# Expert-phase row gathers moved one block further ahead: extra pad columns in the slot table, an early gather of block 2, and shifted pick, gather and table waits

A Trainium2 kernel in raw Bass, reviewed for correctness before it was run.

## The reference

~~~python
import numpy as np
import jax
import jax.numpy as jnp
def _softmax(x, axis=-1):
    return jax.nn.softmax(x, axis=axis)
def _gelu(x):
    return jax.nn.gelu(x, approximate=True)
def _silu(x):
    return jax.nn.silu(x)
def _sigmoid(x):
    return jax.nn.sigmoid(x)
def _layernorm(x, axis=-1, eps=1e-05):
    m = jnp.mean(x, axis=axis, keepdims=True)
    v = jnp.var(x, axis=axis, keepdims=True)
    return (x - m) / jnp.sqrt(v + eps)
def _scatter_add(tgt, idx, src, axis=0):
    return tgt.at[idx].add(src)
def _segment_sum(src, seg, n):
    return jax.ops.segment_sum(src, seg, n)
kernel_name = 'mk_seq_postln_d1_jaxref_r4_32d902'
def setup_inputs(seed: int=0):
    np.random.seed(seed)
    _w = jnp.asarray
    def _L0_attn_setup():
        import jax, jax.numpy as jnp
        import numpy as np
        B, N, D_IN, D_OUT, HEADS = (4, 1024, 256, 256, 16)
        D_HEAD = D_OUT // HEADS
        key = jax.random.key(seed)
        ks = jax.random.split(key, 5)
        x = jax.random.normal(ks[0], (B, N, D_IN), dtype=jnp.float32)
        s_in = 1.0 / np.sqrt(D_IN)
        s_out = 1.0 / np.sqrt(D_OUT)
        Wq = jax.random.normal(ks[1], (D_IN, D_OUT), dtype=jnp.float32) * s_in
        Wk = jax.random.normal(ks[2], (D_IN, D_OUT), dtype=jnp.float32) * s_in
        Wv = jax.random.normal(ks[3], (D_IN, D_OUT), dtype=jnp.float32) * s_in
        Wo = jax.random.normal(ks[4], (D_OUT, D_OUT), dtype=jnp.float32) * s_out
        bo = jnp.zeros((D_OUT,), dtype=jnp.float32)
        return {'x': x, 'Wq': Wq, 'Wk': Wk, 'Wv': Wv, 'Wo': Wo, 'bo': bo}
    _L0_attn_in = _L0_attn_setup()
    def _L0_ffn_setup():
        import jax, jax.numpy as jnp
        import numpy as np
        TOP_K = 2
        CAP_FACTOR = 1.25
        def _gelu(x):
            return 0.5 * x * (1.0 + jnp.tanh(jnp.sqrt(2.0 / jnp.pi) * (x + 0.044715 * x ** 3)))
        key = jax.random.key(seed)
        ks = jax.random.split(key, 6)
        B, S, D, F, E = (4, 512, 256, 1024, 8)
        return {'hidden_states': jax.random.normal(ks[0], (B, S, D), dtype=jnp.float32), 'wr': jax.random.normal(ks[1], (E, D), dtype=jnp.float32) * 0.02, 'w1': jax.random.normal(ks[2], (E, D, F), dtype=jnp.float32) * 0.02, 'b1': jnp.zeros((E, F), dtype=jnp.float32), 'w2': jax.random.normal(ks[3], (E, F, D), dtype=jnp.float32) * 0.02, 'b2': jnp.zeros((E, D), dtype=jnp.float32)}
    _L0_ffn_in = _L0_ffn_setup()
    _d = {'L0_attn_x': _L0_attn_in['x'], 'L0_attn_Wq': _L0_attn_in['Wq'], 'L0_attn_Wk': _L0_attn_in['Wk'], 'L0_attn_Wv': _L0_attn_in['Wv'], 'L0_attn_Wo': _L0_attn_in['Wo'], 'L0_attn_bo': _L0_attn_in['bo'], 'L0_ffn_wr': _L0_ffn_in['wr'], 'L0_ffn_w1': _L0_ffn_in['w1'], 'L0_ffn_b1': _L0_ffn_in['b1'], 'L0_ffn_w2': _L0_ffn_in['w2'], 'L0_ffn_b2': _L0_ffn_in['b2']}
    _x0 = _d['L0_attn_x']
    _d['L0_attn_x'] = jax.random.normal(jax.random.fold_in(jax.random.key(seed), 1), (16, 1024, 256), dtype=_x0.dtype)
    del _x0
    return _d
def reference(L0_attn_x, L0_attn_Wq, L0_attn_Wk, L0_attn_Wv, L0_attn_Wo, L0_attn_bo, L0_ffn_wr, L0_ffn_w1, L0_ffn_b1, L0_ffn_w2, L0_ffn_b2):
    def _L0_attn_ref(x, Wq, Wk, Wv, Wo, bo):
        import jax, jax.numpy as jnp
        import numpy as np
        B, N, D_IN, D_OUT, HEADS = (4, 1024, 256, 256, 16)
        D_HEAD = D_OUT // HEADS
        q = jax.nn.softmax(jnp.einsum('bni,io->bno', x, Wq), axis=-1)
        k = jax.nn.softmax(jnp.einsum('bni,io->bno', x, Wk), axis=-2)
        v = jnp.einsum('bni,io->bno', x, Wv)
        scale = 1.0 / np.sqrt(D_HEAD).astype(np.float32)
        ctx = jnp.einsum('bnd,bne->bde', k, v) * scale
        y = jnp.einsum('bnd,bde->bne', q, ctx) / jnp.float32(D_OUT)
        return jnp.einsum('bnd,de->bne', y, Wo) + bo
    def _L0_ffn_ref(hidden_states, wr, w1, b1, w2, b2):
        import jax, jax.numpy as jnp
        import numpy as np
        TOP_K = 2
        CAP_FACTOR = 1.25
        def _gelu(x):
            return 0.5 * x * (1.0 + jnp.tanh(jnp.sqrt(2.0 / jnp.pi) * (x + 0.044715 * x ** 3)))
        B, S, D = hidden_states.shape
        E = wr.shape[0]
        x = hidden_states.reshape(-1, D)
        T = x.shape[0]
        logits = x @ wr.T
        vals, idx = jax.lax.top_k(logits, TOP_K)
        sparse = jnp.full((T, E), -jnp.inf, dtype=logits.dtype)
        sparse = sparse.at[jnp.arange(T)[:, None], idx].set(vals)
        gating = jax.nn.softmax(sparse, axis=-1)
        cap = max(8, int(max(1, T * TOP_K // E) * CAP_FACTOR))
        mask = (idx[:, :, None] == jnp.arange(E)).any(axis=1)
        pos = jnp.cumsum(mask.astype(jnp.int32), axis=0) - 1
        keep = mask & (pos < cap)
        slot = jnp.where(keep, pos, cap)
        e_grid = jnp.broadcast_to(jnp.arange(E)[None, :], (T, E))
        t_grid = jnp.broadcast_to(jnp.arange(T)[:, None], (T, E))
        dispatch = jnp.full((E, cap + 1), T, dtype=jnp.int32)
        dispatch = dispatch.at[e_grid, slot].set(t_grid)[:, :cap]
        x_pad = jnp.concatenate([x, jnp.zeros((1, D), x.dtype)], axis=0)
        g_pad = jnp.concatenate([gating, jnp.zeros((1, E), gating.dtype)], axis=0)
        xg = x_pad[dispatch]
        h = _gelu(jnp.einsum('ecd,edf->ecf', xg, w1) + b1[:, None, :])
        y = jnp.einsum('ecf,efd->ecd', h, w2) + b2[:, None, :]
        g = g_pad[dispatch, jnp.arange(E)[:, None]]
        wy = y * g[..., None]
        out = jax.ops.segment_sum(wy.reshape(-1, D), dispatch.reshape(-1), num_segments=T + 1)[:T]
        return out.reshape(B, S, D)
    x = L0_attn_x
    x = _layernorm(x + _L0_attn_ref(x, L0_attn_Wq, L0_attn_Wk, L0_attn_Wv, L0_attn_Wo, L0_attn_bo), axis=-1)
    x = _layernorm(x + _L0_ffn_ref(x, L0_ffn_wr, L0_ffn_w1, L0_ffn_b1, L0_ffn_w2, L0_ffn_b2), axis=-1)
    return x
_drawn_inputs = setup_inputs
def setup_inputs(seed=0):
    import zlib
    import numpy as np
    out = dict(_drawn_inputs(seed))
    spreads = {'L0_attn_bo': (0.0, 0.1), 'L0_ffn_b1': (0.0, 0.306), 'L0_ffn_b2': (0.0, 0.1)}
    factors = {'L0_attn_Wq': 8.0, 'L0_attn_Wk': 8.0, 'L0_attn_Wv': 8.0, 'L0_attn_Wo': 8.0}
    for name, (base, spread) in spreads.items():
        noise = np.random.default_rng([zlib.crc32(name.encode()), seed]).standard_normal(out[name].shape)
        drawn = base * np.exp(spread * noise) if base else spread * noise
        out[name] = jnp.asarray(drawn.astype(out[name].dtype))
    for name, factor in factors.items():
        out[name] = (out[name] * factor).astype(out[name].dtype)
    return out
~~~

## The kernel before

This version passed the check below.

Parts that the change does not touch are left out, as marked.

~~~python
import numpy as np
import concourse.bass as bass
from concourse import mybir
from contextlib import ExitStack
def build(nc, x, x_t, wq, wk, wv_t, wo, wo_t, bo, bo_t, wr_t, w1, b1_t, w2, b2, out):
    F = mybir.dt.float32
    R = mybir.dt.float32r
    I = mybir.dt.int32
    ALU = mybir.AluOpType
    ACT = mybir.ActivationFunctionType
    X = mybir.AxisListType.X
    NB, N, D = x.shape
    E, _, FF = w1.shape
    P = 128
    T = NB * N
    TILES = N // P
    PAIRS = TILES // 2
    DK = D // P
    FT = FF // P
    CAP = max(8, int(T * 2 // E * 1.25))
    BLK = 256
    UNITS = 4
    BT = BLK // P
    MINI = 4
    CLOSED = NB - 3
    TCOLS = MINI * BT + E * CAP // P + 2 * BT
    SLOTS = TCOLS * P
    EC = CAP // P
    BLOCKS = CAP // BLK
    HEADS = 16
    CTX_SCALE = 1.0 / float(np.sqrt(D // HEADS)) / D
    EPS = 1e-5
    DROPPED = float(2 ** 23)
    assert FT == 2 * UNITS and CAP % BLK == 0 and NB % 2 == 0 and E % 2 == 0 and TILES == 8 and DK == 2 and FT == 8
    x_rows = x.rearrange("b (p t) d -> b p (t d)", t=TILES)
    xt_rows = x_t.rearrange("b (k p) n -> b p k n", p=P)
    x1_dram = nc.dram_tensor("x1_rows", (T + BLK, D), F, kind="Internal").ap()
    EW = 4
    table_dram = nc.dram_tensor("slot_table", (SLOTS, EW), I, kind="Internal").ap()
    stage_dram = nc.dram_tensor("stage", ((E * BLOCKS + 2) * BLK, D), F, kind="Internal").ap()
    x1_store = x1_dram[0:T, :].rearrange("(b p t) d -> b p (t d)", p=P, t=TILES)
    out_dram = out.rearrange("b n d -> (b n) d")
    out_store = out.rearrange("b (p t) d -> b p (t d)", t=TILES)
    table_rows = table_dram.rearrange("(p c) w -> p (c w)", p=P)
    outer = ExitStack()
    with outer:
        def sem(name):
            return outer.enter_context(nc.semaphore(name))
        def sems(name, n):
            return [sem(f"{name}{i}") for i in range(n)]
        apart = sem("apart")
        def wait_apart(eng, which, value):
            eng.wait_ge(which, value)
            eng.sem_inc(apart, 1)
        def keep(name, shape, dt=F):
            return outer.enter_context(nc.sbuf_tensor(name, shape, dt))
        ident = keep("ident", [P, P])
        keep("ahead", [P, 16])
        w_raw = keep("w_raw", [P, 2 * DK * FF])
        w_hi = [keep("w_hi0", [P, 2 * DK * FF], R), None]
        w_lo = [keep("w_lo0", [P, 2 * DK * FF], R), None]
        keep("behind", [P, 16])
        b1_sb = keep("b1_sb", [P, E * FT])
        plan = keep("plan", [P, 32], I)
        mini_table = keep("mini_table", [P, MINI * BT, EW], I)
        table_in = keep("table_in", [P, E * EC + 2 * BT, EW], I)
        rows = keep("rows", [P, BT, D])
        rows_second = keep("rows_second", [P, BT, D])
        y_raw = keep("y_raw", [P, BT, D])
        base = keep("base", [P, BT, D])
        mini_last = keep("mini_last", [P, BT, D])
        W1 = DK * FF
        w_loaded = sem("w_loaded")
        w_split = sem("w_split")
        bias_loaded = sem("bias_loaded")
        gathered, first_gathered = sem("gathered"), sem("first_gathered")
        attention_left = sem("attention_left")
        ENGINES = 5
        program = outer.enter_context(nc.Block())
        def interleaved(row, k):
            return row.rearrange("p (i k) -> p k i", k=DK)[:, k, :]
        def load_expert(sp, e):
            sp.dma_start(w_raw[:, 0:W1].rearrange("p (k f) -> p k f", k=DK),
                         w1[e, :, :].rearrange("(p k) f -> p k f", p=P)).then_inc(w_loaded, 16)
            sp.dma_start(w_raw[:, W1:2 * W1].rearrange("p (k d) -> p k d", k=FT),
                         w2[e, :, :].rearrange("(k p) d -> p k d", p=P)).then_inc(w_loaded, 16)
        with ExitStack() as phase:
            def sb(name, shape, dt=F):
                return phase.enter_context(nc.sbuf_tensor(name, shape, dt))
            def ps(name, shape):
                return phase.enter_context(nc.psum_tensor(name, shape, F))
            DX = D + E
# ... lines 93 to 125 left out
            score = sb("score", [P, TILES, E])
            pick = sb("pick", [P, 2, TILES, E])
            top = sb("top", [P, 2, TILES])
            best = sb("best", [P, TILES])
# ... lines 130 to 141 left out
            where = [sb(f"where{i}", [P, 2, TILES], I) for i in range(2)]
            entry = [sb(f"entry{i}", [P, 2, TILES, EW], I) for i in range(2)]
            leads = sb("leads", [P, 2, TILES], I)
            blocks_f = sb("blocks_f", [P, 2 * E + 1])
            counts = sb("counts", [P, E])
            pad_entries = sb("pad_entries", [P, TCOLS, EW], I)
            zero_rows = sb("zero_rows", [P, D])
            mini_rows = sb("mini_rows", [P, MINI * BT, D])
            mini_b2 = sb("mini_b2", [P, D])
            mini_hi, mini_lo = sb("mini_hi", [P, DK, BLK], R), sb("mini_lo", [P, DK, BLK], R)
            mini_part = sb("mini_part", [P, MINI * BT])
            mini_stats, mini_mv = sb("mini_stats", [P, BT, 6]), sb("mini_mv", [P, BT, 2])
            mini_rstd, mini_mean = sb("mini_rstd", [P, BT]), sb("mini_mean", [P, BT])
# ... lines 155 to 162 left out
            mini_flat = xt_raw[:, :].rearrange("p (n t d) -> p n t d", t=BT, d=D)
            mini_y = [mini_flat[:, n, :, :] for n in range(MINI - 2)] + [mini_last]
            flat = lambda w: w[:, :, :].rearrange("p k d -> p (k d)")[:, 0:2 * BLK]
            mini_h_hi = [flat(w) for w in (wk_hi, wq_hi, wvo_hi, g_hi)]
# ... lines 167 to 227 left out
            def _(sp):
# ... lines 229 to 257 left out
                for t in range(BT):
                    sp.dma_start(x1_dram[T + t * P:T + (t + 1) * P, :], zero_rows[:, :]).then_inc(pads_stored, 16)
                load_expert(sp, 0)
                sp.dma_start(b1_sb[:, :], b1_t).then_inc(bias_loaded, 16)
# ... lines 262 to 273 left out
                def body(pair, u, x_left=True, xt_left=True, second=False, mini=False):
# ... lines 275 to 284 left out
                    if mini:
# ... lines 286 to 288 left out
                        sp.dma_start(mini_table[:, :, :].rearrange("p c w -> p (c w)"),
                                     table_rows[:, 0:MINI * BT * EW]).then_inc(mini_table_loaded, 16)
                    if xt_left:
                        sp.wait_ge(xt_lo_done, b + 3)
# ... lines 293 to 308 left out
                for u in range(2):
                    sp.wait_ge(entries_written[u], 16 * 2 * TILES * (NB // 2))
                sp.dma_start(table_in[:, :, :].rearrange("p c w -> p (c w)"),
                             table_rows[:, MINI * BT * EW:]).then_inc(rest_loaded, 16)
                for half in range(2):
                    store_alone(NB - 1, half)
# ... lines 315 to 322 left out
            def _(pool):
# ... lines 324 to 335 left out
                made(nc.gpsimd.iota(ints[:, 0, :], pattern=[[-1, E]], base=E, channel_multiplier=0))
                made(nc.gpsimd.iota(ints[:, 1, :], pattern=[[CAP, E]], base=MINI * BLK, channel_multiplier=0))
                for u in range(2):
                    for c in range(2):
# ... lines 340 to 344 left out
                made(nc.gpsimd.memset(mini_rows[:, :, :], 0.0))
                made(nc.gpsimd.tensor_scalar(slot_end[:, :], slot_next[:, :], float(CAP), None, ALU.add))
                nc.gpsimd.memset(minus_half[:, :], -0.5).then_inc(consts_made, 1)
                nc.gpsimd.memset(zero_rows[:, :], 0.0).then_inc(pads_made, 1)
                made(nc.gpsimd.memset(pad_entries[:, :, :], 0))
                for w in range(2):
                    made(nc.gpsimd.iota(pad_entries[:, :, w].rearrange("p (a t) -> p a t", t=BT), pattern=[[0, TCOLS // BT], [P, BT]], base=T, channel_multiplier=1))
                nc.gpsimd.memset(leads[:, :, :], 0).then_inc(pads_made, 1)
                def norm_chain(b):
# ... lines 354 to 373 left out
                EARLY = 3
                AHEAD = 2
# ... lines 376 to 378 left out
                def mini_put(n):
                    wait_apart(pool, mini_y_done, n + 1)
                    for t in range(BT):
                        pool.indirect_dma_start(
                            out=out_dram, out_offset=bass.IndirectOffsetOnAxis(ap=mini_table[:, n * BT + t, 0:1], axis=0),
                            in_=mini_y[n][:, t, :], in_offset=None,
                            bounds_check=T - 1, oob_is_err=False).then_inc(mini_put_done, 16)
                def scatter(b, u, tiles):
                    for t in tiles:
                        for c in range(2):
                            pool.indirect_dma_start(
                                out=table_dram, out_offset=bass.IndirectOffsetOnAxis(ap=where[u][:, c, t:t + 1], axis=0),
                                in_=entry[u][:, c, t, :], in_offset=None,
                                bounds_check=SLOTS - 1, oob_is_err=False).then_inc(entries_written[u], 16)
                pool.wait_ge(pads_stored, 16 * (1 + BT))
                def body(pair, u, first, last):
# ... lines 395 to 417 left out
                    if isinstance(b, int) and b == CLOSED + 1:
                        wait_apart(pool, mini_table_loaded, 16)
                        for c in range(MINI * BT):
                            pool.indirect_dma_start(
                                out=mini_rows[:, c, :], out_offset=None, in_=x1_dram[0:CLOSED * N, :],
                                in_offset=bass.IndirectOffsetOnAxis(ap=mini_table[:, c, 0:1], axis=0),
                                bounds_check=CLOSED * N - 1, oob_is_err=False).then_inc(mini_gathered, 16)
                        return
# ... lines 426 to 442 left out
                wait_apart(pool, rest_loaded, 16)
                for block, dst, landed in ((0, rows, first_gathered), (1, rows_second, gathered)):
                    for t in range(BT):
                        pool.indirect_dma_start(
                            out=dst[:, t, :], out_offset=None, in_=x1_dram,
                            in_offset=bass.IndirectOffsetOnAxis(ap=table_in[:, block * BT + t, 0:1], axis=0)).then_inc(landed, 16)
                pool.wait_ge(mini_put_done, 16 * BT * (MINI - 2))
                pool.sem_inc(attention_left, 1)
            @program.scalar
            def _(act):
# ... lines 453 to 592 left out
                for g in range(UNITS):
                    mini_unit(3, g)
                act.wait_ge(mini_gathered, 16 * MINI * BT)
                nc.scalar.activation(base[:, :, :], mini_rows[:, (MINI - 1) * BT:, :], ACT.Copy).then_inc(mini_base_done, 1)
                act.wait_ge(mini_base_done, 1)
                act.sem_inc(attention_left, 1)
            @program.vector
            def _(dve):
                V = nc.vector
# ... lines 602 to 652 left out
                ROUTE_STEPS = 25
# ... lines 654 to 726 left out
                def body(pair, u, first, last):
                    b = pair * 2 + u
                    prev = pair if u == 1 else pair - 1
                    more = not last
                    split_next = not (isinstance(pair, int) and pair == NB // 2 - 1)
# ... lines 732 to 807 left out
                def close_slots():
                    V.tensor_scalar(closed[:, 0:1], slot_next[:, 0:1], float(MINI * BLK), None, ALU.max).then_inc(closed_step, 1)
                    dve.wait_ge(closed_step, 1)
                    V.tensor_tensor(closed[:, 1:2], closed[:, 0:1], slot_next[:, 0:1], ALU.subtract).then_inc(closed_step, 1)
# ... lines 812 to 893 left out
                def plan_sums():
# ... lines 895 to 897 left out
                    plan_next(V.tensor_copy(plan[:, 0:2 * E + 1], blocks_f[:, :]))
                for n in range(1, MINI):
                    mini_add_up(n - 1)
                    mini_unit(n, 0)
                    mini_unit(n, 1)
                    mini_unit(n, 2)
                    mini_unit(n, 3)
                    if n < MINI - 1:
                        mini_split_lo(n + 1)
                    mini_finish(n - 1)
# ... lines 908 to 910 left out
                    elif n == 2:
                        plan_blocks(13, 17)
                    else:
                        plan_blocks(17, BLOCKS)
                        plan_sums()
                    mini_sum(n)
                dve.wait_ge(mini_y_raw_done, MINI)
                dve.wait_ge(w_split, 2)
                dve.sem_inc(attention_left, 1)
            @program.tensor
            def _(pe):
# ... lines 922 to 969 left out
                def body(pair, u, first, last):
# ... lines 971 to 985 left out
                    def context(j):
                        if j == 0:
                            pe.wait_ge(x_loaded[u], 64 * (pair + 1))
                            if first:
                                pe.wait_ge(wvo_split, 2)
                            else:
                                pe.wait_ge(r_done, TILES * b)
                        pe.wait_ge(kt_done, PAIRS * b + j + 1)
# ... lines 994 to 1000 left out
                    def transpose_q(j):
                        if j == 0:
                            pe.wait_ge(q_exp_done, TILES * (b + 1))
                        if j >= 2:
                            pe.wait_ge(qt_lo_done, PAIRS * b + j - 1)
                        else:
                            pe.wait_ge(kt_done, PAIRS * b + j + 3)
                        for i in range(2):
# ... lines 1009 to 1068 left out
                def mini_rows_turned(n):
                    if n == 0:
                        pe.wait_ge(mini_gathered, 16 * MINI * BT)
                        pe.wait_ge(qt_lo_done, PAIRS * NB - 1)
                    else:
                        pe.wait_ge(mini_lo_done, n)
                    for k in range(DK):
# ... lines 1076 to 1095 left out
                def mini_down(n, g):
                    pe.wait_ge(mini_h_lo_done, n * UNITS + g + 1)
                    if g == 0:
                        if n == 0:
                            pe.wait_ge(qt_lo_done, PAIRS * NB)
                        else:
                            pe.wait_ge(mini_y_raw_done, n)
                    for f in (2 * g, 2 * g + 1):
# ... lines 1104 to 1133 left out
                batches(pe, body)
                for n in range(MINI):
                    for g in range(UNITS):
                        mini_up(n, g)
                    if n == 0:
                        rank(NB - 1)
                    mini_down(n, 0)
                    if n < MINI - 1:
                        mini_rows_turned(n + 1)
                    for g in range(1, UNITS):
                        mini_down(n, g)
                pe.wait_ge(mini_h_used, MINI * UNITS)
                pe.sem_inc(attention_left, 1)
        with ExitStack() as phase:
            def sb(name, shape, dt=F):
                return phase.enter_context(nc.sbuf_tensor(name, shape, dt))
            def ps(name, shape):
                return phase.enter_context(nc.psum_tensor(name, shape, F))
            w_hi[1] = sb("w_hi1", [P, 2 * DK * FF], R)
            w_lo[1] = sb("w_lo1", [P, 2 * DK * FF], R)
            TCOLS = E * EC
            table = sb("table", [P, BT + TCOLS + 2 * BT, EW], I)
            pick_idx, base_idx, put_idx = (sb(f"{n}_idx", [P, BT], I) for n in ("pick", "base", "put"))
            gate = sb("gate", [P, BT, 2])
            part = sb("part", [P, BT])
            stats = sb("stats_b", [P, BT, 6])
            mean_var = sb("mean_var_b", [P, BT, 2])
            rstd, mean, minus_half = sb("rstd_b", [P, BT]), sb("mean_b", [P, BT]), sb("minus_half_b", [P, BT])
            sb("spare", [P, 32])
            xt_hi, xt_lo = sb("bt_hi", [P, DK, BLK], R), sb("bt_lo", [P, DK, BLK], R)
            h_hi = sb("h_hi", [P, UNITS, 2 * BLK], R)
            h_lo = sb("h_lo", [P, UNITS, 2 * BLK], R)
            b2_sb = sb("b2_sb", [P, E * D])
            y = sb("y", [P, BT, D])
            x4 = sb("x4", [P, BLK // 32, D // 4])
            x1_next = sb("x1_next", [P, BT, D])
            h_ps = ps("h_ps", [P, UNITS, 2 * BLK])
            y_ps = ps("y_ps", [P, BT, D])
            t_ps = ps("tb_ps", [P, 2 * BLK])
            table_padded = sem("table_padded")
            idx_ready = sem("idx_ready")
            put_done, put_ready = sem("put_done"), sem("put_ready")
            stored, first_stored = sem("stored"), sem("first_stored")
            x4_loaded, first_turned = sem("x4_loaded"), sem("first_turned")
            next_loaded = sem("next_loaded")
            base_done, base_loaded = sem("base_done"), sem("base_loaded")
            var_done, root_done = sem("var_done"), sem("root_done")
            sum_step, pick_ready, base_ready, gate_ready = sem("sum_step"), sem("pick_ready"), sem("base_ready"), sem("gate_ready")
            xt_ready, bt_hi_done, bt_lo_done = sem("xt_ready"), sem("bt_hi_done"), sem("bt_lo_done")
            h_ready, gelu_done, h_hi_done, h_lo_done, h_used = (
                sem("h_ready"), sem("gelu_done"), sem("h_hi_done"), sem("h_lo_done"), sem("h_used"))
            y_raw_done, y_done, b2_loaded = sem("y_raw_done"), sem("y_done"), sem("b2_loaded")
            STEPS = 6
            def blocks_of(eng, e):
                return (eng.value_load(plan[0:1, bass.ds(e, 1)], min_val=5, max_val=BLOCKS),
                        eng.value_load(plan[0:1, bass.ds(e + E, 1)], min_val=0, max_val=(E - 1) * BLOCKS))
            def all_blocks(eng):
                return eng.value_load(plan[0:1, 2 * E:2 * E + 1], min_val=5 * E, max_val=E * BLOCKS)
# ... lines 1192 to 1198 left out
            def column(n, w):
                return table[:, bass.ds(n * BT, BT), w]
            @program.sync
            def _(sp):
                def block_of(n):
                    return stage_dram[bass.ds(n * BLK, BLK), :]
                def store_rows(n, src, done):
                    sp.dma_start(block_of(n).rearrange("(t p) d -> p t d", p=P), src[:, :, :]).then_inc(done, 16)
# ... lines 1207 to 1214 left out
                sp.wait_ge(first_gathered, 16 * BT)
                store_rows(0, rows, first_stored)
                sp.wait_ge(gathered, 16 * BT)
                store_rows(1, rows_second, stored)
                load_x4(1)
                sp.wait_ge(first_stored, 16)
                load_next(0)
                total = all_blocks(sp)
                with sp.Fori(0, total) as n:
                    wait_apart(sp, base_done, n + 1)
                    load_next(n + 1)
                    wait_apart(sp, gathered, 16 * BT * (n + 2))
                    store_rows(n + 2, rows, stored)
                    wait_apart(sp, xt_ready, n + 1)
                    load_x4(n + 2)
                wait_apart(sp, x4_loaded, 64 * (total + 1))
                wait_apart(sp, next_loaded, 16 * (total + 1))
                wait_apart(sp, put_done, 16 * BT * (total + 1) + 16)
            @program.gpsimd
            def _(pool):
                G = nc.gpsimd
                pool.wait_ge(attention_left, ENGINES)
                G.tensor_copy(table[:, 0:BT, :], mini_table[:, (MINI - 1) * BT:, :]).then_inc(table_padded, 1)
                G.tensor_copy(table[:, BT:BT + EC, :], table_in[:, 0:EC, :]).then_inc(table_padded, 1)
                G.memset(minus_half[:, :], -0.5).then_inc(table_padded, 1)
                pool.wait_ge(table_padded, 3)
                def gather(n):
                    pool.wait_ge(stored, 16 * (n - 1))
                    wait_apart(pool, pick_ready, n - 1)
                    for t in range(BT):
                        pool.indirect_dma_start(
                            out=rows[:, t, :], out_offset=None, in_=x1_dram,
                            in_offset=bass.IndirectOffsetOnAxis(ap=pick_idx[:, t:t + 1], axis=0)).then_inc(gathered, 16)
                def root(n):
                    pool.wait_ge(var_done, n + 1)
                    G.tensor_tensor(rstd[:, :], rstd[:, :], minus_half[:, :], ALU.pow).then_inc(root_done, 1)
                def take_up_sums(n):
                    pool.wait_ge(base_done, n + 1)
                    wait_apart(pool, base_ready, n + 1)
                    for t in range(BT):
                        pool.indirect_dma_start(
                            out=base[:, t, :], out_offset=None, in_=out_dram,
                            in_offset=bass.IndirectOffsetOnAxis(ap=base_idx[:, t:t + 1], axis=0),
                            bounds_check=T - 1, oob_is_err=False).then_inc(base_loaded, 16)
                def put(n, unit=None):
                    wait_apart(pool, y_done, n + 1)
                    if unit is not None:
                        wait_apart(pool, h_used, n * UNITS + unit)
                    for t in range(BT):
                        pool.indirect_dma_start(
                            out=out_dram, out_offset=bass.IndirectOffsetOnAxis(ap=put_idx[:, t:t + 1], axis=0),
                            in_=y[:, t, :], in_offset=None,
                            bounds_check=T - 1, oob_is_err=False).then_inc(put_done, 16)
                G.iota(put_idx[:, :], pattern=[[P, BT]], base=T, channel_multiplier=1).then_inc(table_padded, 1)
                pool.wait_ge(y_raw_done, 1)
                wait_apart(pool, table_padded, 4)
                pool.indirect_dma_start(
                    out=out_dram, out_offset=bass.IndirectOffsetOnAxis(ap=put_idx[:, 0:1], axis=0),
                    in_=y[:, 0, :], in_offset=None,
                    bounds_check=T - 1, oob_is_err=False).then_inc(put_done, 16)
                for t in range(BT):
                    pool.indirect_dma_start(
                        out=out_dram, out_offset=bass.IndirectOffsetOnAxis(ap=mini_table[:, (MINI - 2) * BT + t, 0:1], axis=0),
                        in_=mini_last[:, t, :], in_offset=None,
                        bounds_check=T - 1, oob_is_err=False).then_inc(mini_put_done, 16)
                def lay_table(e):
                    before = pool.value_load(plan[0:1, E + e:E + e + 1], min_val=5 * e, max_val=e * BLOCKS)
                    cols = EC + 2 * BT if e == E - 1 else EC
                    G.tensor_copy(table[:, bass.ds(before * BT + BT, cols), :],
                                  table_in[:, e * EC:e * EC + cols, :]).then_inc(table_padded, 1)
                    pool.wait_ge(table_padded, 4 + e)
                pool.wait_ge(first_stored, 16)
                def first_body(n, lays=()):
                    root(n)
                    put(n)
                    gather(n + 2)
                    for e in lays:
                        lay_table(e)
                    pool.wait_ge(put_done, 16 * BT * (n + 1) + 16)
                    take_up_sums(n)
                def body(n, lays=(None, None)):
                    root(n)
                    take_up_sums(n)
                    if lays[0] is not None:
                        lay_table(lays[0])
                    put(n, 1)
                    gather(n + 2)
                    if lays[1] is not None:
                        lay_table(lays[1])
                def expert(e):
                    blocks, before = blocks_of(pool, e)
                    first_body(before)
                    with pool.Fori(1, blocks) as block:
                        body(before + block)
                first_body(0, (1, 2))
                body(1, (3, 4))
                body(2, (5, 6))
                body(3, (7, None))
                blocks, _ = blocks_of(pool, 0)
                pool.wait_ge(mini_put_done, 16 * BT * (MINI - 1))
                with pool.Fori(4, blocks) as block:
                    body(block)
                expert(1)
                with pool.Fori(1, E // 2) as half:
                    for eu in range(2):
                        expert(half * 2 + eu)
                total = all_blocks(pool)
                root(total)
                put(total)
                pool.wait_ge(gathered, 16 * BT * (total + 1))
            @program.scalar
            def _(act):
                def split_hi():
                    nc.scalar.activation(xt_hi[:, :, :].rearrange("p k n -> p (k n)"), t_ps[:, :], ACT.Copy).then_inc(bt_hi_done, 1)
                act.wait_ge(attention_left, ENGINES)
                act.wait_ge(first_turned, 1)
                split_hi()
                act.dma_start(b2_sb[:, :], b2.rearrange("(a e) d -> a (e d)", a=1).broadcast_to([P, E * D])).then_inc(b2_loaded, 16)
                load_expert(act, 1)
                def lay_base(n):
                    act.wait_ge(sum_step, STEPS * n + 1)
                    act.wait_ge(next_loaded, 16 * (n + 1))
                    nc.scalar.activation(base[:, :, :], x1_next[:, :, :], ACT.Copy).then_inc(base_done, 1)
                def body(n, e, eu, late_base=0, load=False):
                    for g in range(UNITS):
                        wait_apart(act, h_ready, n * UNITS + g + 1)
                        for i in range(2):
                            half = h_ps[:, g, i * BLK:(i + 1) * BLK]
                            nc.scalar.activation(half, half, ACT.Gelu_apprx_tanh,
                                                 bias=b1_sb[:, bass.ds(e * FT + 2 * g + i, 1)]).then_inc(gelu_done, 1)
                        act.wait_ge(gelu_done, n * FT + 2 * g + 2)
                        nc.scalar.activation(h_hi[:, g, :], h_ps[:, g, :], ACT.Copy).then_inc(h_hi_done, 1)
# ... lines 1347 to 1359 left out
                    body(before + 4, e, eu, 0, load)
                    with act.Fori(5, blocks) as block:
                        body(before + block, e, eu)
                with act.Fori(0, E // 2 - 1) as half:
                    for eu in range(2):
                        expert(half * 2 + eu, eu, True)
                for eu in range(2):
                    expert(E - 2 + eu, eu, False)
            @program.vector
            def _(dve):
                V = nc.vector
                dve.wait_ge(attention_left, ENGINES)
                V.memset(y[:, :, :], 0.0).then_inc(y_raw_done, 1)
                def split_lo(n):
                    dve.wait_ge(bt_hi_done, n + 1)
                    V.tensor_tensor(xt_lo[:, :, :].rearrange("p k n -> p (k n)"), t_ps[:, :],
                                    xt_hi[:, :, :].rearrange("p k n -> p (k n)").bitcast(F), ALU.subtract).then_inc(bt_lo_done, 1)
                def pick(n):
                    dve.wait_ge(gathered, 16 * BT * (n - 1))
                    V.tensor_copy(pick_idx[:, :], column(n + 1, 0)).then_inc(pick_ready, 1)
                def turn_rows(n):
                    dve.wait_ge(x4_loaded, 64 * n)
                    V.transpose(t_ps[:, :].rearrange("p (b g i) -> p b g i", b=DK, i=32),
                                x4[:, :, :].rearrange("p g (i b) -> p b g i", b=DK)).then_inc(xt_ready, 1)
                def gates(n):
                    V.tensor_copy(gate[:, :, :], table[:, bass.ds(n * BT, BT), 2:4].bitcast(F)).then_inc(gate_ready, 1)
                    dve.wait_ge(gate_ready, n + 1)
                    V.tensor_scalar(part[:, :], gate[:, :, 1], -1.0, 1.0, ALU.mult, ALU.add).then_inc(put_ready, 1)
                def add_up(n):
                    dve.wait_ge(y_raw_done, n + 1)
                    dve.wait_ge(put_ready, n + 1)
                    if not (isinstance(n, int) and n == 0):
                        dve.wait_ge(base_loaded, 16 * BT * n)
                    for t in range(BT):
                        ins = V.scalar_tensor_tensor(y_raw[:, t, :], y_raw[:, t, :], gate[:, t, 0:1], base[:, t, :],
                                                     ALU.mult, ALU.add)
                    ins.then_inc(sum_step, 1)
# ... lines 1397 to 1422 left out
                split_lo(0)
                dve.wait_ge(table_padded, 4)
                gates(0)
                CH = 2 * DK * FF // 8
                def split_piece(e, eu, piece):
                    cols = slice(piece * CH, (piece + 1) * CH)
                    dve.wait_ge(w_loaded, 32 * (e + 2))
                    V.tensor_copy(w_hi[1 - eu][:, cols], w_raw[:, cols]).then_inc(w_split, 1)
                    dve.wait_ge(w_split, 3 + e * 16 + piece * 2)
                    V.tensor_tensor(w_lo[1 - eu][:, cols], w_raw[:, cols], w_hi[1 - eu][:, cols].bitcast(F),
                                    ALU.subtract).then_inc(w_split, 1)
                def body(n, e, eu, turn=None, split=False):
                    late = turn == 1
                    if split and late:
                        split_piece(e, eu, 2)
                    if not late:
                        add_up(n)
                        base_of(n)
                        spread(n)
                    for g in range(UNITS):
                        dve.wait_ge(h_hi_done, n * UNITS + g + 1)
                        V.tensor_tensor(h_lo[:, g, :], h_ps[:, g, :], h_hi[:, g, :].bitcast(F), ALU.subtract).then_inc(h_lo_done, 1)
                        if late and g == 1:
                            add_up(n)
                            base_of(n)
                            spread(n)
                        if g == UNITS - 2:
                            turn_rows(n + 1)
                        if g == (2 if late else 0):
                            factors(n)
                            finish_rows(n)
                        if g == UNITS - 1:
                            if split and not late:
                                split_piece(e, eu, 2 * turn)
                            split_lo(n + 1)
                            if e == 0 and turn == 3:
                                dve.wait_ge(table_padded, 4 + E - 1)
                            pick(n + 2)
                            gates(n + 1)
                            if split:
                                split_piece(e, eu, 2 * turn + 1)
                    dve.wait_ge(y_done, n + 1)
                    if e == 0 and turn == 0:
                        dve.wait_ge(b2_loaded, 16)
                    wait_apart(dve, h_used, (n + 1) * UNITS)
                    V.tensor_tensor(y_raw[:, :, :], y_ps[:, :, :],
                                    b2_sb[:, bass.ds(e * D, D)].rearrange("p (a d) -> p a d", a=1).broadcast_to([P, BT, D]),
                                    ALU.add).then_inc(y_raw_done, 1)
                def expert(half, eu, last):
                    e = half * 2 + eu
                    blocks, before = blocks_of(dve, e)
                    for turn in range(4):
                        body(before + turn, e, eu, turn, not last)
                    with dve.Fori(4, blocks) as block:
                        body(before + block, e, eu)
                for e in range(E):
                    expert(e // 2, e % 2, e == E - 1)
                total = all_blocks(dve)
                add_up(total)
                spread(total)
                factors(total)
                finish_rows(total)
            @program.tensor
            def _(pe):
                pe.wait_ge(attention_left, ENGINES)
                pe.wait_ge(first_gathered, 16 * BT)
                for k in range(DK):
                    for t in range(BT):
                        c = k * BLK + t * P
                        ins = nc.tensor.transpose(t_ps[:, c:c + P], interleaved(rows[:, t, :], k), ident[:, :])
                ins.then_inc(first_turned, 1)
                def between(half, eu):
                    wait_apart(pe, w_split, 2 + 16 * (half * 2 + eu))
# ... lines 1496 to 1533 left out
def kernel(L0_attn_x, L0_attn_Wq, L0_attn_Wk, L0_attn_Wv, L0_attn_Wo, L0_attn_bo,
# ... lines 1535 to 1538 left out
    NB, N, D = x.shape
    P, TILES = 128, N // 128
    E, FF = L0_ffn_b1.shape
# ... lines 1542 to 1553 left out
    args = [nc.dram_tensor(f"in_{n}", a.shape, mybir.dt.from_np(a.dtype), kind="ExternalInput").ap() for n, a in arrays.items()]
    out = nc.dram_tensor("out", (NB, N, D), mybir.dt.float32, kind="ExternalOutput").ap()
# ... lines 1556 to 1559 left out
~~~

## The change

The change deepens the prefetch of expert blocks by one. Block 2 is gathered into `rows` before the block loop, with indices taken straight from `table_in`. Each trip `n` then picks and gathers block `n + 3` instead of `n + 2`, so the stage store on the sync queue finds its rows already landed. The tables gain one more block of pad columns, a filler tensor `aside` is added and `spare` shrinks.

~~~diff
--- before.py
+++ after.py
@@ -22,9 +22,9 @@
     UNITS = 4
     BT = BLK // P
     MINI = 4
     CLOSED = NB - 3
-    TCOLS = MINI * BT + E * CAP // P + 2 * BT
+    TCOLS = MINI * BT + E * CAP // P + 3 * BT
     SLOTS = TCOLS * P
     EC = CAP // P
     BLOCKS = CAP // BLK
     HEADS = 16
@@ -62,9 +62,10 @@
         keep("behind", [P, 16])
         b1_sb = keep("b1_sb", [P, E * FT])
         plan = keep("plan", [P, 32], I)
         mini_table = keep("mini_table", [P, MINI * BT, EW], I)
-        table_in = keep("table_in", [P, E * EC + 2 * BT, EW], I)
+        table_in = keep("table_in", [P, E * EC + 3 * BT, EW], I)
+        keep("aside", [P, 24])
         rows = keep("rows", [P, BT, D])
         rows_second = keep("rows_second", [P, BT, D])
         y_raw = keep("y_raw", [P, BT, D])
         base = keep("base", [P, BT, D])
@@ -1151,16 +1152,16 @@
                 return phase.enter_context(nc.psum_tensor(name, shape, F))
             w_hi[1] = sb("w_hi1", [P, 2 * DK * FF], R)
             w_lo[1] = sb("w_lo1", [P, 2 * DK * FF], R)
             TCOLS = E * EC
-            table = sb("table", [P, BT + TCOLS + 2 * BT, EW], I)
+            table = sb("table", [P, BT + TCOLS + 3 * BT, EW], I)
             pick_idx, base_idx, put_idx = (sb(f"{n}_idx", [P, BT], I) for n in ("pick", "base", "put"))
             gate = sb("gate", [P, BT, 2])
             part = sb("part", [P, BT])
             stats = sb("stats_b", [P, BT, 6])
             mean_var = sb("mean_var_b", [P, BT, 2])
             rstd, mean, minus_half = sb("rstd_b", [P, BT]), sb("mean_b", [P, BT]), sb("minus_half_b", [P, BT])
-            sb("spare", [P, 32])
+            sb("spare", [P, 24])
             xt_hi, xt_lo = sb("bt_hi", [P, DK, BLK], R), sb("bt_lo", [P, DK, BLK], R)
             h_hi = sb("h_hi", [P, UNITS, 2 * BLK], R)
             h_lo = sb("h_lo", [P, UNITS, 2 * BLK], R)
             b2_sb = sb("b2_sb", [P, E * D])
@@ -1239,9 +1240,9 @@
                 G.memset(minus_half[:, :], -0.5).then_inc(table_padded, 1)
                 pool.wait_ge(table_padded, 3)
                 def gather(n):
                     pool.wait_ge(stored, 16 * (n - 1))
-                    wait_apart(pool, pick_ready, n - 1)
+                    wait_apart(pool, pick_ready, n - 2)
                     for t in range(BT):
                         pool.indirect_dma_start(
                             out=rows[:, t, :], out_offset=None, in_=x1_dram,
                             in_offset=bass.IndirectOffsetOnAxis(ap=pick_idx[:, t:t + 1], axis=0)).then_inc(gathered, 16)
@@ -1278,17 +1279,22 @@
                         in_=mini_last[:, t, :], in_offset=None,
                         bounds_check=T - 1, oob_is_err=False).then_inc(mini_put_done, 16)
                 def lay_table(e):
                     before = pool.value_load(plan[0:1, E + e:E + e + 1], min_val=5 * e, max_val=e * BLOCKS)
-                    cols = EC + 2 * BT if e == E - 1 else EC
+                    cols = EC + 3 * BT if e == E - 1 else EC
                     G.tensor_copy(table[:, bass.ds(before * BT + BT, cols), :],
                                   table_in[:, e * EC:e * EC + cols, :]).then_inc(table_padded, 1)
                     pool.wait_ge(table_padded, 4 + e)
                 pool.wait_ge(first_stored, 16)
+                wait_apart(pool, first_turned, 1)
+                for t in range(BT):
+                    pool.indirect_dma_start(
+                        out=rows[:, t, :], out_offset=None, in_=x1_dram,
+                        in_offset=bass.IndirectOffsetOnAxis(ap=table_in[:, 2 * BT + t, 0:1], axis=0)).then_inc(gathered, 16)
                 def first_body(n, lays=()):
                     root(n)
                     put(n)
-                    gather(n + 2)
+                    gather(n + 3)
                     for e in lays:
                         lay_table(e)
                     pool.wait_ge(put_done, 16 * BT * (n + 1) + 16)
                     take_up_sums(n)
@@ -1297,9 +1303,9 @@
                     take_up_sums(n)
                     if lays[0] is not None:
                         lay_table(lays[0])
                     put(n, 1)
-                    gather(n + 2)
+                    gather(n + 3)
                     if lays[1] is not None:
                         lay_table(lays[1])
                 def expert(e):
                     blocks, before = blocks_of(pool, e)
@@ -1320,9 +1326,9 @@
                         expert(half * 2 + eu)
                 total = all_blocks(pool)
                 root(total)
                 put(total)
-                pool.wait_ge(gathered, 16 * BT * (total + 1))
+                pool.wait_ge(gathered, 16 * BT * (total + 2))
             @program.scalar
             def _(act):
                 def split_hi():
                     nc.scalar.activation(xt_hi[:, :, :].rearrange("p k n -> p (k n)"), t_ps[:, :], ACT.Copy).then_inc(bt_hi_done, 1)
@@ -1374,9 +1380,9 @@
                     dve.wait_ge(bt_hi_done, n + 1)
                     V.tensor_tensor(xt_lo[:, :, :].rearrange("p k n -> p (k n)"), t_ps[:, :],
                                     xt_hi[:, :, :].rearrange("p k n -> p (k n)").bitcast(F), ALU.subtract).then_inc(bt_lo_done, 1)
                 def pick(n):
-                    dve.wait_ge(gathered, 16 * BT * (n - 1))
+                    wait_apart(dve, gathered, 16 * BT * (n - 1))
                     V.tensor_copy(pick_idx[:, :], column(n + 1, 0)).then_inc(pick_ready, 1)
                 def turn_rows(n):
                     dve.wait_ge(x4_loaded, 64 * n)
                     V.transpose(t_ps[:, :].rearrange("p (b g i) -> p b g i", b=DK, i=32),
@@ -1454,11 +1460,11 @@
                         if g == UNITS - 1:
                             if split and not late:
                                 split_piece(e, eu, 2 * turn)
                             split_lo(n + 1)
-                            if e == 0 and turn == 3:
-                                dve.wait_ge(table_padded, 4 + E - 1)
-                            pick(n + 2)
+                            if e == 0 and turn in (2, 3):
+                                dve.wait_ge(table_padded, 4 + (1 if turn == 2 else E - 1))
+                            pick(n + 3)
                             gates(n + 1)
                             if split:
                                 split_piece(e, eu, 2 * turn + 1)
                     dve.wait_ge(y_done, n + 1)
~~~

## The check

The check is the build for the chip, then a run in the instruction-level simulator with its race detector on. The run must end, and the outputs must be finite and agree with the reference within bounds. The ways it can end:

A. it passes
B. a data race: two accesses to the same memory (SBUF, PSUM or DRAM) that nothing orders, a PSUM bank conflict among them
C. a semaphore race: a wait that different increments can meet, or an increment or clear that is not ordered with a wait and can change what the wait sees
D. deadlock or hang: instructions wait on each other for ever, whether the build finds the cycle, the simulator stops, or the run times out
E. NaN or inf turns up in an output or on the way
F. wrong values: finite, but they differ from the reference by more than the check allows
G. a read of memory that was never written or still holds another tile's data, or an access out of bounds
H. the build refuses the kernel: no space, an operand or instruction that the hardware rules do not allow, or a check of the builder such as low-precision accumulation
I. the chip stops the program with an error

## The review, before the run

Sizes: T = 16384, CAP = 5120, BLOCKS = 20, EC = 40, BT = 2. Block `n` brings `gathered` to 32·n, starting with block 1.

**Table bounds, safe.** `TCOLS` becomes 8 + 320 + 6 = 334, which is even, so the pad iota still divides. The last pick is block `total + 2` ≤ 162. It reads `column(163)`, columns 326 to 327 of a 328-column `table`. `lay_table(7)` copies 46 columns from at most 282, ending at 328. Unused entries hold pad rows T to T+255, which exist in `x1_dram`. `stage_dram` still receives blocks 0 to 161 only.

**Early index, safe.** Block 2 is `table_in` columns 4 and 5, which is `2 * BT + t`. It belongs to expert 0, since every expert has at least 5 blocks. `rest_loaded` was awaited on Pool.

**`table` reads against lays, safe.** Picks 3 and 4 read columns 8 to 11, and `lay_table(1)` writes from column 12 up. Pick 5 reads columns 12 to 13 behind `table_padded` ≥ 5, and later lays start at column 22 or beyond. Pick 6 waits for 11. Lay 7 runs in Pool's trip 3 before `gather(6)`, and what it needs comes from the earlier part of trip 3 on the other engines, so there is no cycle.

**`pick_idx`, safe.** `pick(3)` is the first increment of `pick_ready`, so `n - 2` is right. `pick(n)` waits for `gathered` 32·(n−1), so the previous gather has finished with the indices.

**`rows`, safe.** `gather(n + 3)` waits for `stored` 16·(n+2). The early gather waits for `first_stored`, which covers the store of block 0, and for `first_turned`, which covers the PE transposes.

**Progress, safe.** Store `n + 2` needs `base_done` n+1 and `gathered` 32·(n+2). Both come from trip n or earlier. The final count 32·(total + 2) matches the number of gathers.

**`gathered` at the start, doubtful.** Pool issues block 1 into `rows_second` at the end of the first phase, for 32 increments. The sync engine runs `store_rows(0, rows, first_stored)`, then `sp.wait_ge(gathered, 16 * BT)`, then `store_rows(1, rows_second, stored)`.

Previously the first gather of the loop was `gather(2)`. It waited for `stored` ≥ 16, the store of block 1, and therefore came after sync had passed its wait for 32.

The inlined gather of block 2 drops that wait. It has only `pool.wait_ge(first_stored, 16)` and `wait_apart(pool, first_turned, 1)`. The `first_stored` increment comes from a DMA that sync issues before its wait on `gathered`. Beyond `attention_left`, `first_turned` depends only on `first_gathered`. Pool's earlier waits (`attention_left`, `table_padded`, `y_raw_done`) show no dependence on that wait either, and Pool does not wait on `gathered` itself.

So four DMAs can be outstanding on `gathered`: two for block 1 and two for block 2. Sync's wait for 32 could be met by 16 from each, with half of `rows_second` not landed. The Trainium skill's "DMA: Bandwidth & Descriptors" warns of exactly this for two in-flight DMAs on one semaphore, and says queue order does not order completions.

In practice block 1 has probably landed long before, so values would likely be right. An ordering check does not rely on such timing. The code elsewhere avoids the pattern: `first_gathered` and `first_stored` exist so that blocks 0 and 1 do not share a counter.

Later trips are sound. `gather(n + 3)` follows sync's wait for 32·(n+2) through `stored`, and DVE's wait through `pick_ready`.

**Space.** The second phase needs about 140 KB per partition. The first phase grows by 160 bytes. Its full size is not shown, but a refusal is unlikely.

**Numerics.** Unchanged. If slot numbers are scaled by `TCOLS` in fp32 in the code left out, 334·42752 ≈ 14.3M stays below 2^24.

The least trusted place is the early gather's `.then_inc(gathered, 16)` with no order against sync's wait for 32.

A 0.19, B 0.05, C 0.68, D 0.03, E 0.005, F 0.01, G 0.01, H 0.02, I 0.005

Forecast: C

## The result

The version failed with a semaphore race.

~~~text
SemaphoreRace: Pool (I-5558) increments semaphore 104:gathered from 32 to 48 and is not ordered after SP (I-5446)'s wait for it >= 32, which can be met by Pool (I-1192) (incremented it to 16), Pool (I-1195) (incremented it to 32) and also by Pool (I-1195) (incremented it to 32) and this update: on hardware the wait may pass after either.
~~~

## The repair

A later version passed the same check. Against the failing version:

~~~diff
--- before.py
+++ after.py
@@ -1279,18 +1279,19 @@
                         in_=mini_last[:, t, :], in_offset=None,
                         bounds_check=T - 1, oob_is_err=False).then_inc(mini_put_done, 16)
                 def lay_table(e):
                     before = pool.value_load(plan[0:1, E + e:E + e + 1], min_val=5 * e, max_val=e * BLOCKS)
                     cols = EC + 3 * BT if e == E - 1 else EC
                     G.tensor_copy(table[:, bass.ds(before * BT + BT, cols), :],
                                   table_in[:, e * EC:e * EC + cols, :]).then_inc(table_padded, 1)
                     pool.wait_ge(table_padded, 4 + e)
                 pool.wait_ge(first_stored, 16)
+                wait_apart(pool, stored, 16)
                 wait_apart(pool, first_turned, 1)
                 for t in range(BT):
                     pool.indirect_dma_start(
                         out=rows[:, t, :], out_offset=None, in_=x1_dram,
                         in_offset=bass.IndirectOffsetOnAxis(ap=table_in[:, 2 * BT + t, 0:1], axis=0)).then_inc(gathered, 16)
                 def first_body(n, lays=()):
                     root(n)
                     put(n)
                     gather(n + 3)
~~~

## Why

`gathered` counts landed row gathers, 16 per indirect DMA, so a block of `BT` = 2 tiles adds 32. Block 1 is gathered into `rows_second` at the end of the first phase and takes the counter to 32. These are the tool's I-1192 (to 16) and I-1195 (to 32). The sync engine then runs, in order:

- `store_rows(0, rows, first_stored)`
- `sp.wait_ge(gathered, 16 * BT)`, the wait for 32
- `store_rows(1, rows_second, stored)`

Before the change, the next increment of `gathered` came from `gather(2)`, which began with `pool.wait_ge(stored, 16 * (n - 1))`, that is `stored` ≥ 16. Only the store of block 1 brings `stored` to 16, and sync issues it after its wait for 32. The next increment was therefore ordered after that wait.

The change gathers block 2 before the loop, with its own inlined DMAs, and leaves that wait out. What stands in front is `pool.wait_ge(first_stored, 16)` and `wait_apart(pool, first_turned, 1)`. Sync issues the store of block 0 before its wait on `gathered`, so `first_stored` does not show that the wait has passed. `first_turned` comes from the PE transposes of `rows`, which wait on `first_gathered`. Pool itself never waits for `gathered` to reach 32 there.

So the DMAs of blocks 1 and 2 may be outstanding together on one counter. A wait for 32 can be met by both tiles of block 1. It can also be met by I-1195 and the first tile of block 2 (I-5558, 32 to 48 in the simulated order) while I-1192 has not landed. That is the message: I-5558 "is not ordered after SP (I-5446)'s wait for it >= 32". In the second case `store_rows(1, rows_second, stored)` would copy a tile that is not there yet.

The repair is one line, `wait_apart(pool, stored, 16)`, placed after the `first_stored` wait and before the early gather. It restores the order `gather(2)` used to have: `stored` at 16 means sync has passed its wait for 32 and the store of block 1 has landed. Block 2's increments then cannot help meet that wait. This is a cure by real ordering, not a quieting of the checker. It closes no cycle: in the second phase, sync waits before the store of block 1 only for `attention_left`, which Pool has waited for too, and for the gathers of blocks 0 and 1, which Pool issued in the first phase.

The `first_stored` and `first_turned` waits serve another purpose: they protect `rows`, which the early gather overwrites, from the store of block 0 and the transposes. The pad columns, the `aside` and `spare` fillers, `lay_table`, the `table_padded` values, the shifted `pick` and `gather` indices and the `wait_apart` in `pick` play no part. The repair leaves all of them as they were, and the check passed.

Not settled: whether a plain `pool.wait_ge(stored, 16)` would also pass (not run). What the extra increment of `apart` is for is not stated in the code printed above. The simulator stopped at the race, so the values this version would have given are unknown.

## On a chip

The hazard is real on a chip: the Trainium skill's "DMA: Bandwidth & Descriptors" reports stale data on trn2 when two in-flight DMAs share one semaphore, and here it would put old bytes of `rows_second` into the stage rows of block 1. By the code it needs part of a block 1 gather still not landed when enough of block 2's increments have arrived to make up the missing count, although Pool waits for the end of the first phase and for the store of block 0 in between, so it would probably be rare. No chip run is shown.

## The review in hindsight

The forecast was right, in both letter and place. The deciding step was comparing the inlined gather with the old `gather(2)`. The review noted that the old one "waited for `stored` ≥ 16, the store of block 1". It then checked each remaining wait for an order after sync's wait for 32. The key observation was that `first_stored` "comes from a DMA that sync issues before its wait on `gathered`", so a wait that protects `rows` does not order the new increments after sync's wait for 32. The mix it described, 16 from each block with half of `rows_second` not landed, is the one in the tool's message. Closing the later trips through `stored` and `pick_ready` kept the suspicion on the early gather alone, and the repair touches nothing else.

## What to carry to other kernels

When a DMA is hoisted out of a helper to start earlier, list every wait the helper began with and ask what each one ordered. A wait that guards a buffer may also be what keeps a semaphore's next increment behind an earlier wait on that semaphore. For each counter shared by several DMAs, check that an increment beyond a waited value cannot help meet that wait, for example because it is issued only after the waiter is known to have passed. A signal from a DMA that the waiter issued before its wait does not prove that; one issued after it can, if nothing else can bring its semaphore to the value waited for.
